# A change to a kernel

A Trainium2 kernel in raw Bass. Each change is traced through the code before it is run; then its result is given, and at the end why.

## The inputs

From the reference program:

~~~python
kernel_name = 'mk_vit_tower_postln_d1_tok_img768_r4_76e0e3'
~~~

The reference program's inputs, by name, type and shape:

~~~text
x: float32 [64, 3, 112, 112]
L0_tok_W: float32 [192, 768]
L0_attn_w_attn: float32 [192, 576]
L0_attn_b_attn: float32 [576]
L0_attn_w_proj: float32 [192, 192]
L0_attn_b_proj: float32 [192]
L0_attn_rel_emb: float32 [511, 16]
L0_ffn_Wg: float32 [8, 192]
L0_ffn_bg: float32 [8]
L0_ffn_Wqkv: float32 [576, 192]
L0_ffn_bqkv: float32 [576]
L0_ffn_Wproj: float32 [192, 192]
L0_ffn_bproj: float32 [192]
L0_ffn_A: float32 [8, 16, 192]
L0_ffn_ba: float32 [8, 16]
L0_ffn_Bm: float32 [8, 576, 16]
L0_ffn_bb: float32 [8, 576]
~~~

## The kernel

This version passes the check below. Parts that the changes do not touch are left out, as marked.

~~~python
from contextlib import ExitStack
import concourse.bass as bass
from concourse import mybir
F32 = mybir.dt.float32
BF16 = mybir.dt.bfloat16
U32 = mybir.dt.uint32
ALU = mybir.AluOpType
ACT = mybir.ActivationFunctionType
AX = mybir.AxisListType
S = 49
T = 2 * S
TILES = 32
TOK = TILES * T
NB = 128
BLOCKS = (TOK + NB - 1) // NB
E = 192
C = 96
H = 12
KX = 6
NE = 8
R = 16
ER = NE * R
PB = 64
PP = PB + S
HB = 3
HB2 = 8
AW = NB + S - 1
RING = 6 * T
LEAD = 8
XS = 5
OS = 3
VR = 6
VB = 4
SCALE = 0.25
LORA_SCALE = 2.0
EPS = 1e-5
NEG = -1e30
V0 = 384
def first_token(b):
    return NB * b
def tokens(b):
    return min(NB, TOK - NB * b)
def last_tile(b):
    return (NB * b + tokens(b) - 1) // T
def first_use(b):
    return max(0, -(-(NB * b - T + 1) // T))
def block_of(t):
    return (T * t + T - 1) // NB
CHAINS = [(1, t) for t in range(LEAD)]
# ... lines 50 to 53 left out
SLOT2 = [CHAINS.index((2, t)) for t in range(TILES)]
TAIL = SLOT1[-1] + 1
def attention_of(n):
    return CHAINS[n][0] if n < TAIL else 0
def by_slot(slots):
    return lambda n: [b for b in range(BLOCKS) if slots[b] == n]
START = [SLOT1[first_use(b)] for b in range(BLOCKS)]
DONE1 = [SLOT1[last_tile(b)] + (b == BLOCKS - 1) for b in range(BLOCKS)]
DONE2 = [SLOT2[last_tile(b)] + (b == BLOCKS - 1) for b in range(BLOCKS)]
FIRST = -3
SLOTS = max(DONE2) + 3
ROUTED = [n + 4 + (n > LEAD and attention_of(n + 5) == 2) for n in DONE1]
WORK = {n: 0.0 for n in range(-9, SLOTS)}
# ... lines 67 to 72 left out
EMBED = [max(FIRST, n - 3) for n in START]
QKV1 = [max(FIRST + 1, n - 2) for n in START]
QKV2 = [max(ROUTED[b] + 1, SLOT2[first_use(b)] - 2) for b in range(BLOCKS)]
for slots, work in ((EMBED, 13), (QKV1, 14 - 3), (QKV2, 19)):
    for n in slots:
        WORK[n] += work
def spread(slots, work, window):
    for n in slots:
        WORK[n] -= work
    best = {FIRST - 1: (0, [])}
    for b in range(BLOCKS):
        first, last = window(b)
        reached = {}
        for n in range(first, last + 1):
            cost = (WORK[n] + work) ** 2 - WORK[n] ** 2
            ways = [(c + cost + 2000 * (m == n), way + [n]) for m, (c, way) in best.items() if m <= n]
            if ways:
                reached[n] = min(ways)
        best = reached
    slots[:] = min(best.values())[1]
    for n in slots:
        WORK[n] += work
for _ in range(8):
    spread(EMBED, 13, lambda b: (max(FIRST, START[b] - 8), max(FIRST, QKV1[b] - 1)))
    spread(QKV1, 14 - 3, lambda b: (max(FIRST + 1, START[b] - 5, EMBED[b] + 1), max(FIRST + 1, START[b] - 2)))
    spread(QKV2, 19, lambda b: (ROUTED[b] + 1, max(ROUTED[b] + 1, SLOT2[first_use(b)] - 2 + (SLOT2[first_use(b)] > len(CHAINS) - 6))))
embeds = by_slot(EMBED)
turns = by_slot(QKV1)
out1 = by_slot([n + 2 for n in DONE1])
turns1 = by_slot([n + 3 for n in DONE1])
routers = by_slot(ROUTED)
qkv2s = by_slot(QKV2)
OUT2 = [n + 2 + (n + 2 in [m + 2 for m in DONE1]) for n in DONE2]
out2 = by_slot(OUT2)
norm2 = by_slot([n + (n < len(CHAINS)) for n in OUT2])
def h1_bank(n):
    return 6 if turns(n) and not qkv2s(n) else 4
def embed_bank(n):
    return 6 if turns(n) or qkv2s(n) else 5
def moves(t):
    found = []
    for s in range(2):
        at = 0
        while at < S:
            b, row = divmod(T * t + S * s + at, NB)
            k = min(NB - row, S - at)
            found.append((b, row, s, at, k))
            at += k
    return found
def moved(t):
    return 32 * sum(len(moves(u)) for u in range(t % VB, t + 1, VB))
def tiles_from(n, slots):
    return [t for t in range(TILES) if slots[block_of(t)] == n]
def attention(n):
    return CHAINS[n] if 0 <= n < len(CHAINS) else (0, 0)
def pieces(b):
    slot, n = first_token(b) % RING, tokens(b)
    head = min(n, RING - slot)
    return [(slot, 0, head)] + ([(0, head, n - head)] if n > head else [])
def build(nc, x, tok_w, w1a_in, w1b_in, add1_in, const_in, p1_in, lora_in, w2_in, b2_in, p2_in, out):
    with ExitStack() as ctx:
        def sb(name, shape, dt=F32):
            return ctx.enter_context(nc.sbuf_tensor(name, shape, dt))
        def sem(name):
            return ctx.enter_context(nc.semaphore(name))
        ps = ctx.enter_context(nc.psum_tensor("ps", [128, 8, 512], F32))
        const = sb("const", [128, 266])
        ident = const[:, 0:128]
# ... lines 141 to 146 left out
        xs = sb("xs", [128, XS, KX, NB])
# ... lines 148 to 165 left out
        class Layer:
            def __init__(self, n):
# ... lines 168 to 183 left out
                self.qk_done = sem(f"qk_done{n}")
                self.qk_ready = sem(f"qk_ready{n}")
                self.kbd_ready = sem(f"kbd_ready{n}")
                self.v_done = sem(f"v_done{n}")
                self.v_rows = sem(f"v_rows{n}")
                self.v_ready = [sem(f"v_ready{n}_{u}") for u in range(VB)]
                self.proj_done = sem(f"proj_done{n}")
                self.res_ready = sem(f"res_ready{n}")
                self.st_ready = sem(f"st_ready{n}")
                self.mv_ready = sem(f"mv_ready{n}")
                self.lnv_ready = sem(f"lnv_ready{n}")
                self.rstd_ready = sem(f"rstd_ready{n}")
                self.shift_ready = sem(f"shift_ready{n}")
                self.ln_ready = sem(f"ln_ready{n}")
        L1 = Layer(1)
        L2 = Layer(2)
        probs = [sb(f"probs{u}", [PP, H, 64]) for u in range(2)]
        pt = [sb(f"pt{u}", [PP, 6, PP]) for u in range(2)]
        mx = sb("mx", [PP, H])
        psum = sb("psum", [PP, H])
        rsum = sb("rsum", [PP, H])
        o_sb = [sb(f"o{u}", [128, E]) for u in range(OS)]
        nmax = sb("nmax", [128, BLOCKS])
        ex = sb("ex", [128, NE])
        esum = sb("esum", [128, 1])
        resum = sb("resum", [128, 1])
        top8 = sb("top8", [128, 8])
        idx8 = sb("idx8", [128, 8], U32)
# ... lines 212 to 216 left out
        scores_done = sem("scores_done")
        mx_ready = sem("mx_ready")
        sub_ready = sem("sub_ready")
        exp_ready = sem("exp_ready")
        sum_ready = sem("sum_ready")
# ... lines 222 to 237 left out
        hw_ready = sem("hw_ready")
# ... lines 239 to 242 left out
        x_loaded = [sem(f"x_loaded{u}") for u in range(XS)]
# ... lines 244 to 259 left out
        zeros_ready = sem("zeros_ready")
        block = ctx.enter_context(nc.Block())
        @block.sync
        def _(sp):
            for u in range(3):
                sp.dma_start(xs[:, 0, 2 * u:2 * u + 2], x[0, :, 2 * u:2 * u + 2]).then_inc(x0_loaded[u], 16)
            sp.dma_start(xs[:, 1], x[1]).then_inc(x_loaded[1], 16)
            sp.dma_start(w1a[:], w1a_in).then_inc(w1a_loaded, 16)
            sp.dma_start(w1b[:], w1b_in).then_inc(w1b_loaded, 16)
            sp.dma_start(add1[:], add1_in).then_inc(add1_loaded, 16)
            sp.dma_start(p1[:], p1_in).then_inc(p1_loaded, 16)
            def load_late(n):
                if n == 1:
                    sp.dma_start(lora[:], lora_in).then_inc(lora_loaded, 16)
                if n == 2:
                    sp.dma_start(w2[:], w2_in).then_inc(w2_loaded, 16)
                if n == 3:
                    sp.dma_start(b2[:], b2_in).then_inc(b2_loaded, 16)
                if n == 6:
                    sp.dma_start(p2[:], p2_in).then_inc(p2_loaded, 16)
            def place_values(L, t, slot_of):
                sp.wait_ge(v1_ready if L is L1 else L.v_rows, block_of(t) + 1)
                if t >= VB:
                    sp.wait_ge(pv_done, slot_of[t - VB] + 1)
                for b, row, s, at, k in moves(t):
                    for e in range(2):
                        sp.dma_start(L.vbd[t % VB][e * PB + at:e * PB + at + k, s].rearrange("p (u e c) -> p u e c", u=3, e=2)[:, :, e],
                                     L.vrow[b % VR][row:row + k, e * C:(e + 1) * C].rearrange("p (u c) -> p u c", u=3)).then_inc(L.v_ready[t % VB], 16)
            sp.wait_ge(zeros_ready, 2)
            for n in range(FIRST, SLOTS):
                for t in tiles_from(n - 1, QKV1):
# ... lines 291 to 294 left out
                for b in norm2(n):
                    k = tokens(b)
                    sp.wait_ge(L2.ln_ready, b + 1)
                    sp.dma_start(out[first_token(b):first_token(b) + k], o_sb[b % OS][0:k]
                                 ).then_inc(out_stored[b % OS], 16)
            for u in range(OS):
                sp.wait_ge(out_stored[u], 16 * len(range(u, BLOCKS, OS)))
        @block.gpsimd
        def _(pool):
# ... lines 304 to 315 left out
            moved_k = masks_ready, 1
            def block_diagonal(n):
                nonlocal moved_k
                layer, t = attention(n)
                if not layer:
                    return
                L, slot_of = (L1, SLOT1) if layer == 1 else (L2, SLOT2)
                pool.wait_ge(L.qk_ready, block_of(t) + 1)
                if t >= 2:
                    pool.wait_ge(scores_done, slot_of[t - 2] + 1)
                if L is L1:
                    pool.wait_ge(*upper)
                at = T * t % RING
                for e in range(2):
                    last = nc.gpsimd.tensor_scalar(L.kbd[t % 2][:, e], L.k[:, :, at:at + T], L.mask[:, e:e + 1], L.scale,
                                                   ALU.mult, ALU.mult)
                last.then_inc(L.kbd_ready, 1)
                if L is L1:
                    moved_k = L1.kbd_ready, t + 1
            def normalise(L, b, to):
                nonlocal upper
                k = tokens(b)
                pool.wait_ge(*moved_k)
                pool.wait_ge(L.rstd_ready, b + 1)
                nc.gpsimd.tensor_scalar(L.shift[0:k, b:b + 1], L.mv[0:k, b, 0:1], L.rstd[0:k, b:b + 1], -1.0,
                                        ALU.mult, ALU.mult).then_inc(L.shift_ready, 1)
                pool.wait_ge(L.shift_ready, b + 1)
                nc.gpsimd.tensor_scalar(to, L.res[b % 2][0:k], L.rstd[0:k, b:b + 1], L.shift[0:k, b:b + 1],
                                        ALU.mult, ALU.add).then_inc(L.ln_ready, 1)
                upper = L.ln_ready, b + 1
            def bias_values(b):
                nonlocal upper
                k = tokens(b)
                if b == 0:
                    pool.wait_ge(add1_loaded, 16)
                pool.wait_ge(*moved_k)
                pool.wait_ge(L1.v_rows, b + 1)
                nc.gpsimd.tensor_tensor(L1.vrow[b % VR][0:k], L1.vrow[b % VR][0:k], v_add[0:k], ALU.add
                                        ).then_inc(v1_ready, 1)
                upper = v1_ready, b + 1
            for n in (-2, -1):
                block_diagonal(n + 2)
                for b in turns(n):
                    bias_values(b)
            for n in range(SLOTS):
                for b in out1(n):
                    normalise(L1, b, h[0:tokens(b), b, :])
                for b in norm2(n):
                    if b >= OS:
                        pool.wait_ge(out_stored[b % OS], 16 * (b // OS))
                    normalise(L2, b, o_sb[b % OS][0:tokens(b)])
                block_diagonal(n + 2)
                for b in turns(n):
                    bias_values(b)
        @block.tensor
        def _(pe):
            def embed(b, bank, free, pieces=range(KX)):
                k = tokens(b)
                if free:
                    pe.wait_ge(*free)
                if b > 0:
                    pe.wait_ge(x_loaded[b % XS], 16 * ((b - 1) // XS + 1 if b % XS == 0 else b // XS + 1))
                for m in pieces:
                    if b == 0 and m % 2 == 0:
                        pe.wait_ge(x0_loaded[m // 2], 16)
                        pe.wait_ge(tokw_loaded[m // 2], 16)
                    last = nc.tensor.matmul(ps[0:k, bank, 0:E], xs[:, b % XS, m, 0:k], tokw[:, m, :],
                                            start=(m == 0), stop=(m == KX - 1))
                if m == KX - 1:
                    last.then_inc(emb_done, 1)
                return h_ready, b + 1
            def transpose_h(b, free):
                k = tokens(b)
                if free:
                    pe.wait_ge(*free)
                pe.wait_ge(h_ready, b + 1)
                if b == 0:
                    pe.wait_ge(const_loaded, 16)
                nc.tensor.transpose(ps[:, 5, 0:k], h[0:k, b, 0:128], ident[0:k, 0:k])
                nc.tensor.transpose(ps[0:64, 5, NB:NB + k], h[0:k, b, 128:E], ident[0:k, 0:k]).then_inc(htr_done, 1)
                return rest_ready, b + 1
            def project_qkv1(b, free, emptied):
# ... lines 398 to 401 left out
                def chunk(m):
                    return ps[:, 4:6, :].rearrange("p b n -> p (b n)")[:, 256 + m * NB:256 + m * NB + k]
# ... lines 404 to 416 left out
                return L1.qk_ready, b + 1
            def project_qk2(b, free):
                k, lo = tokens(b), first_token(b)
                if free:
                    pe.wait_ge(*free)
                for m in range(3):
                    cols = slice(m * 128, (m + 1) * 128)
                    nc.tensor.matmul(ps[:, 4, m * NB:m * NB + k], w2[0:C, 1, cols], h1t[0:C, 1, b % HB2, 0:k],
                                     start=True, stop=False)
                    nc.tensor.matmul(ps[:, 4, m * NB:m * NB + k], w2[:, 0, cols], h1t[:, 0, b % HB2, 0:k],
                                     start=False, stop=False)
                    last = nc.tensor.matmul(ps[:, 4, m * NB:m * NB + k], b2[:, cols], hwt[:, b % HB2, 0:k],
                                            start=False, stop=True)
                last.then_inc(L2.qk_done, 1)
                return L2.qk_ready, b + 1
            def scores(L, t, n):
                if n > 0:
                    pe.wait_ge(sub_ready, n)
                else:
                    pe.wait_ge(masks_ready, 1)
                if L is L1:
                    for half in range(2):
                        rows = slice(64 * half, 64 * half + 64)
                        nc.tensor.matmul(ps[:, half, 0:6 * S], ident2_bf[rows], causal[rows], start=True, stop=False)
                pe.wait_ge(L.kbd_ready, t + 1)
                at = T * t % RING
                for m in range(3):
                    for half in range(2):
                        for s in range(2):
                            last = nc.tensor.matmul(
                                ps[s * PB:s * PB + S, half, m * T:(m + 1) * T],
                                L.q[32 * half:32 * half + 32, m, at + s * S:at + (s + 1) * S],
                                L.kbd[t % 2][32 * half:32 * half + 32, :, m, s * S:(s + 1) * S],
                                start=(L is L2), stop=(L is L2 or m == 2))
                last.then_inc(scores_done, 1)
            def project_v(L, b, parts, free):
                k = tokens(b)
                if free:
                    pe.wait_ge(*free)
                for m, (src, w) in enumerate(parts):
                    last = nc.tensor.matmul(ps[0:k, 5, 0:E], src[:, 0:k], w[:, V0:V0 + E],
                                            start=(m == 0), stop=(m == len(parts) - 1))
                last.then_inc(L.v_done, 1)
                return L.v_rows, b + 1
            def transpose_probs(n, free):
                pf = probs[n % 2][:].rearrange("p h j -> p (h j)")
                if n > 0:
                    pe.wait_ge(yt_ready, n)
                if free:
                    pe.wait_ge(*free)
                pe.wait_ge(p_ready, n + 1)
                for half in range(2):
                    for g in range(3):
                        k = (3 * half + g) * 128
                        last = nc.tensor.transpose(ps[0:PP, 2 + half, g * PP:(g + 1) * PP], pf[:, k:k + PP],
                                                   ident[0:PP, 0:PP])
                    last.then_inc(ptr_done[half], 1)
            def weigh_values(L, t, n):
                pe.wait_ge(L.v_ready[t % VB], moved(t))
                values = L.vbd[t % VB][:].rearrange("p s (u c g) -> p s u c g", u=3, g=2)
                for half in range(2):
                    pe.wait_ge(pt_ready[half], n + 1)
                    for s in range(2):
                        for g in range(3):
                            last = nc.tensor.matmul(
                                ps[32 * g:32 * g + 32, 2, half * T + s * S:half * T + (s + 1) * S],
                                values[:, s, (3 * half + g) // 2, :, (3 * half + g) % 2],
                                pt[n % 2][:, 3 * half + g, s * PB:s * PB + S], start=True, stop=True)
                last.then_inc(pv_done, 1)
            def out_project(L, w, b, slot_of, free):
                k, lo = tokens(b), first_token(b)
                if free:
                    pe.wait_ge(*free)
                pe.wait_ge(yt_ready, slot_of[last_tile(b)] + 1)
                nc.tensor.matmul(ps[0:k, 6, 0:E], yt[0:C, 1, lo:lo + k], w[0:C, 1, :], start=True, stop=False)
                nc.tensor.matmul(ps[0:k, 6, 0:E], yt[:, 0, lo:lo + k], w[:, 0, :], start=False, stop=True
                                 ).then_inc(L.proj_done, 1)
                return L.res_ready, b + 1
            def transpose_h1(b, bank, free):
                k = tokens(b)
                if free:
                    pe.wait_ge(*free)
                pe.wait_ge(L1.ln_ready, b + 1)
                for c in range(2):
                    last = nc.tensor.transpose(ps[0:C, bank, c * NB:c * NB + k], h[0:k, b, c * C:(c + 1) * C],
                                               ident[0:k, 0:k])
                last.then_inc(h1tr_done, 1)
                return h1t_ready, b + 1
            def route(b):
                k, lo = tokens(b), first_token(b)
                if b > 0:
                    pe.wait_ge(hw_ready, b)
                pe.wait_ge(h1t_ready, b + 1)
                nc.tensor.matmul(ps[0:k, 7, 0:ER + NE], h1t[0:C, 1, b % HB2, 0:k], lora[0:C, 1, :],
                                 start=True, stop=False)
                nc.tensor.matmul(ps[0:k, 7, 0:ER + NE], h1t[0:C + 1, 0, b % HB2, 0:k], lora[:, 0, :],
                                 start=False, stop=True).then_inc(route_done, 1)
            def transpose_hw(b):
                k = tokens(b)
                pe.wait_ge(hw_ready, b + 1)
                nc.tensor.transpose(ps[0:1 + NE, 3, 128:128 + k], comb[0:k], ident[0:k, 0:k])
                nc.tensor.transpose(ps[0:ER, 3, 0:k], hw[0:k], ident[0:k, 0:k]).then_inc(hwtr_done, 1)
                return hwt_ready, b + 1
            def values2(b):
                return [(h1t[0:C, 1, b % HB2], w2[0:C, 1, :]), (h1t[:, 0, b % HB2], w2[:, 0, :]),
                        (hwt[:, b % HB2], b2[:])]
            def keep_busy(count):
                pe.wait_ge(L2.qk_ready, BLOCKS)
                for _ in range(count):
                    nc.tensor.matmul(ps[:, 4, 0:128], ident, ident, start=True, stop=True)
            LAST = len(CHAINS) - 1
            bank3 = bank4 = bank5 = bank6 = None
            for n in range(FIRST, SLOTS):
                before, u = attention(n - 1)
                for b in out1(n):
                    if b == 0:
                        pe.wait_ge(p1_loaded, 16)
                        pe.wait_ge(ones_ready, 1)
                    bank6 = out_project(L1, p1, b, SLOT1, bank6)
                bare = bool(routers(n) and not turns(n) and not qkv2s(n) and not embeds(n))
                if not bare:
                    for b in out2(n):
                        if b == 0:
                            pe.wait_ge(p2_loaded, 16)
                        if n > LAST:
                            keep_busy(2)
                        bank6 = out_project(L2, p2, b, SLOT2, bank6)
                split = bool(n <= 0 and turns(n))
                if split:
                    for b in embeds(n):
                        embed(b, 6, bank6, range(KX // 2))
                for b in turns(n):
                    bank5 = transpose_h(b, bank5)
                if split:
                    for b in embeds(n):
                        bank6 = embed(b, 6, None, range(KX // 2, KX))
                if before:
                    if n == 1:
                        pe.wait_ge(zeros_ready, 2)
                    if n == LAST:
                        keep_busy(5)
                    if n == LAST + 1:
                        keep_busy(4)
                    transpose_probs(n - 1, bank3)
                    if n >= LAST:
                        keep_busy(3)
                for b in turns1(n):
                    if h1_bank(n) == 6:
                        bank6 = transpose_h1(b, 6, bank6)
                    else:
                        bank4 = transpose_h1(b, 4, bank4)
                for b in qkv2s(n):
                    pe.wait_ge(hwt_ready, b + 1)
                    if b == 0:
                        pe.wait_ge(w2_loaded, 16)
                        pe.wait_ge(b2_loaded, 16)
                    bank5 = project_v(L2, b, values2(b), bank5)
                    bank4 = project_qk2(b, bank4)
                for b in turns(n):
                    pe.wait_ge(ht_ready, b + 1)
                    if b == 0:
                        pe.wait_ge(w1a_loaded, 16)
                        pe.wait_ge(w1b_loaded, 16)
                    bank4 = bank5 = project_qkv1(b, bank4, bank5)
                if not split:
                    for b in embeds(n):
                        if embed_bank(n) == 5:
                            bank5 = embed(b, 5, bank5)
                        else:
                            bank6 = embed(b, 6, bank6)
                if before == 1:
                    weigh_values(L1, u, n - 1)
                if before == 2:
                    weigh_values(L2, u, n - 1)
                if bare:
                    for b in out2(n):
                        if b == 0:
                            pe.wait_ge(p2_loaded, 16)
                        if n > LAST:
                            keep_busy(2)
                        bank6 = out_project(L2, p2, b, SLOT2, bank6)
                layer, t = attention(n + 1)
                fresh = bool(layer == 2 and block_of(t) in qkv2s(n))
                if layer and not fresh:
                    scores(L1 if layer == 1 else L2, t, n + 1)
                for b in routers(n):
                    bank3 = transpose_hw(b)
                for b in turns1(n):
                    if b == 0:
                        pe.wait_ge(lora_loaded, 16)
                    route(b)
                if fresh:
                    scores(L2, t, n + 1)
        @block.scalar
        def _(act):
            nc.scalar.preload_act_table_set("natural_log_exp_and_others")
            for u in range(3):
                act.dma_start(tokw[:, 2 * u:2 * u + 2], tok_w[:, 2 * u:2 * u + 2]).then_inc(tokw_loaded[u], 16)
            act.dma_start(const[:], const_in).then_inc(const_loaded, 16)
            def load_x(b):
                act.dma_start(xs[:, b % XS], x[b]).then_inc(x_loaded[b % XS], 16)
            for b in range(2, XS):
                load_x(b)
            def take_h(b, bank):
                k = tokens(b)
                act.wait_ge(emb_done, b + 1)
                nc.scalar.copy(h[0:k, b, :], ps[0:k, bank, 0:E]).then_inc(h_ready, 1)
                if b + XS < BLOCKS:
                    load_x(b + XS)
            def take_ht(b):
                k = tokens(b)
                act.wait_ge(htr_done, b + 1)
                if b >= HB:
                    act.wait_ge(L1.v_done, b - HB + 1)
                nc.scalar.copy(ht0[:, b % HB, 0, 0:k], ps[:, 5, 0:k]).then_inc(ht_ready, 1)
                for p0 in (0, 64):
                    last = nc.scalar.copy(ht0[p0:p0 + 64, b % HB, 1, 0:k], ps[0:64, 5, NB:NB + k])
                last.then_inc(rest_ready, 1)
            def take_k2(b):
                L = L2
                act.wait_ge(L.qk_done, b + 1)
                gone = last_tile(b) - RING // T
                if gone >= 0:
                    act.wait_ge(scores_done, SLOT2[gone] + 1)
                src = ps[:, 4, 0:3 * NB].rearrange("p (m n) -> p m n", m=3)
                for slot, at, k in pieces(b):
                    nc.scalar.copy(L.k[:, :, slot:slot + k], src[64:128, :, at:at + k])
            def take_q2(b):
                L = L2
                src = ps[:, 4, 0:3 * NB].rearrange("p (m n) -> p m n", m=3)
                for slot, at, k in pieces(b):
                    last = nc.scalar.activation(L.q[:, :, slot:slot + k], src[0:64, :, at:at + k], ACT.Copy,
                                                scale=SCALE)
                last.then_inc(L.qk_ready, 1)
            def exponent(n):
                act.wait_ge(sub_ready, n + 1)
                p = probs[n % 2][:, :, 0:S]
                nc.scalar.activation(p, p, ACT.Exp).then_inc(exp_ready, 1)
            def take_v(L, b, at, slot_of):
                k = tokens(b)
                act.wait_ge(L.v_done, b + 1)
                if b >= VR:
                    act.wait_ge(pv_done, slot_of[last_tile(b - VR)] + 1)
                nc.scalar.copy(L.vrow[b % VR][0:k], ps[0:k, 5, at:at + E]).then_inc(L.v_rows, 1)
            def take_pt(n):
                if n >= 2:
                    act.wait_ge(pv_done, n - 1)
                for half in range(2):
                    act.wait_ge(ptr_done[half], n + 1)
                    nc.scalar.copy(pt[n % 2][:, 3 * half:3 * half + 3, :].rearrange("p g i -> p (g i)"),
                                   ps[0:PP, 2 + half, 0:3 * PP]).then_inc(pt_ready[half], 1)
            def take_y(n, t):
                act.wait_ge(pv_done, n + 1)
                nc.scalar.copy(yt[0:C, :, T * t:T * t + T],
                               ps[0:C, 2, 0:2 * T].rearrange("p (c t) -> p c t", c=2)).then_inc(yt_ready, 1)
            def take_h1(b, bank):
                k, lo = tokens(b), first_token(b)
                act.wait_ge(h1tr_done, b + 1)
                if b >= HB2:
                    act.wait_ge(L2.qk_done, b - HB2 + 1)
                nc.scalar.copy(h1t[0:C, :, b % HB2, 0:k],
                               ps[0:C, bank, 0:2 * NB].rearrange("p (c t) -> p c t", c=2)[:, :, 0:k]
                               ).then_inc(h1t_ready, 1)
            def router_exp(b):
                k = tokens(b)
                act.wait_ge(nmax_ready, b + 1)
                nc.scalar.activation(ex[0:k], ps[0:k, 7, ER:ER + NE], ACT.Exp, bias=nmax[0:k, b:b + 1],
                                     accum_out=esum[0:k, 0:1]).then_inc(ex_ready, 1)
            def take_hw(b):
                k, lo = tokens(b), first_token(b)
                act.wait_ge(hwtr_done, b + 1)
                nc.scalar.copy(h1t[C:C + 1 + NE, 0, b % HB2, 0:k], ps[0:1 + NE, 3, 128:128 + k])
                nc.scalar.copy(hwt[:, b % HB2, 0:k], ps[0:ER, 3, 0:k]).then_inc(hwt_ready, 1)
            def inverse_deviation(L, b):
                k = tokens(b)
                act.wait_ge(L.mv_ready, b + 1)
                nc.scalar.activation(L.lnv[0:k, b:b + 1], L.mv[0:k, b, 1:2], ACT.Ln, bias=eps_col[0:k, 0:1]
                                     ).then_inc(L.lnv_ready, 1)
                act.wait_ge(L.lnv_ready, b + 1)
                nc.scalar.activation(L.rstd[0:k, b:b + 1], L.lnv[0:k, b:b + 1], ACT.Exp, scale=-0.5
                                     ).then_inc(L.rstd_ready, 1)
            for n in range(FIRST, SLOTS):
                layer, t = attention(n)
                before, u = attention(n - 1)
                for b in routers(n):
                    router_exp(b)
                for b in turns(n):
                    take_ht(b)
                if n <= 0 and turns(n):
                    for b in embeds(n):
                        take_h(b, 6)
                if before:
                    take_pt(n - 1)
                for b in turns1(n):
                    take_h1(b, h1_bank(n))
                if n == 0:
                    act.wait_ge(masks_ready, 1)
                if layer:
                    exponent(n)
                for b in norm2(n):
                    inverse_deviation(L2, b)
                for b in qkv2s(n):
                    take_v(L2, b, 0, SLOT2)
                    take_k2(b)
                    if turns(n) or embeds(n):
                        take_q2(b)
                for b in turns(n):
                    take_v(L1, b, NB, SLOT1)
                if not (n <= 0 and turns(n)):
                    for b in embeds(n):
                        take_h(b, embed_bank(n))
                if before:
                    take_y(n - 1, u)
                if not turns(n) and not embeds(n):
                    for b in qkv2s(n):
                        take_q2(b)
                for b in out1(n):
                    inverse_deviation(L1, b)
                for b in routers(n):
                    take_hw(b)
        @block.vector
        def _(dve):
            nc.vector.memset(probs[0][:], 0.0)
            for u in range(VB):
                last = nc.vector.memset(L1.vbd[u][:], 0.0)
            last.then_inc(zeros_ready, 1)
            nc.vector.memset(probs[1][:], 0.0)
            nc.vector.memset(comb[:], 1.0)
            for u in range(VB):
                last = nc.vector.memset(L2.vbd[u][:], 0.0)
            last.then_inc(zeros_ready, 1)
            nc.vector.memset(yt[C:C + 1, 0, :], 1.0)
            nc.vector.memset(h1t[C:C + 1 + NE, 0], 1.0).then_inc(ones_ready, 1)
            dve.wait_ge(zeros_ready, 2)
            dve.wait_ge(const_loaded, 16)
            dve.wait_ge(add1_loaded, 16)
            nc.vector.tensor_tensor(qk_add, qk_add, qk_bias[:, :, None].to_broadcast([128, 3, AW]), ALU.add
                                    ).then_inc(add1_ready, 1)
            dve.wait_ge(add1_ready, 1)
            score_view = ps[0:PP, 0:2, 0:6 * S].rearrange("p b (h j) -> p b h j", j=S)
            def probs_view(n):
                return probs[n % 2][:].rearrange("p (b h) j -> p b h j", b=2)[:, :, :, 0:S]
            def spread(a):
                return a[:].rearrange("p (b h) -> p b h", b=2)[:, :, :, None].to_broadcast([PP, 2, 6, S])
            def largest(n):
                dve.wait_ge(scores_done, n + 1)
                nc.vector.tensor_reduce(mx[:].rearrange("p (b h) -> p b h", b=2), score_view, AX.X, ALU.max
                                        ).then_inc(mx_ready, 1)
            def subtract(n):
                dve.wait_ge(mx_ready, n + 1)
                if n >= 2:
                    dve.wait_ge(ptr_done[1], n - 1)
                nc.vector.tensor_tensor(probs_view(n), score_view, spread(mx), ALU.subtract
                                        ).then_inc(sub_ready, 1)
            def take_qk1(b):
                dve.wait_ge(L1.qk_done, b + 1)
                dve.wait_ge(L1.v_rows, b + 1)
                gone = last_tile(b) - RING // T
                if gone >= 0:
                    dve.wait_ge(scores_done, SLOT1[gone] + 1)
                src = ps[:, 4:6, :].rearrange("p b n -> p (b n)")[:, 256:256 + 3 * NB].rearrange("p (m n) -> p m n", m=3)
                place = first_token(b) % S
                for slot, at, k in pieces(b):
                    last = nc.vector.tensor_tensor(qk1[:, :, slot:slot + k], src[:, :, at:at + k],
                                                   qk_add[:, :, place + at:place + at + k], ALU.add)
                last.then_inc(L1.qk_ready, 1)
            def sum_probs(n):
                dve.wait_ge(exp_ready, n + 1)
                nc.vector.tensor_reduce(psum[:].rearrange("p (b h) -> p b h", b=2), probs_view(n), AX.X, ALU.add
                                        ).then_inc(sum_ready, 1)
            def invert_sums(n):
                dve.wait_ge(sum_ready, n + 1)
                nc.vector.reciprocal(rsum[:], psum[:]).then_inc(rsum_ready, 1)
            def scale_probs(n):
                dve.wait_ge(rsum_ready, n + 1)
                nc.vector.tensor_tensor(probs_view(n), probs_view(n), spread(rsum), ALU.mult).then_inc(p_ready, 1)
            def add_residual(L, b):
                k = tokens(b)
                dve.wait_ge(L.proj_done, b + 1)
                if b >= 2:
                    dve.wait_ge(L.ln_ready, b - 1)
                nc.vector.tensor_tensor(L.res[b % 2][0:k], ps[0:k, 6, 0:E], h[0:k, b, :], ALU.add
                                        ).then_inc(L.res_ready, 1)
            def ln_stats(L, b):
                k = tokens(b)
                dve.wait_ge(L.res_ready, b + 1)
                nc.vector.bn_stats(L.st[0:k], L.res[b % 2][0:k]).then_inc(L.st_ready, 1)
            def ln_aggregate(L, b):
                k = tokens(b)
                dve.wait_ge(L.st_ready, b + 1)
                nc.vector.memset(L.pad[:], 0.0)
                nc.vector.bn_aggr(L.mv[0:k, b, :], L.st[0:k]).then_inc(L.mv_ready, 1)
            def router_max(b):
                k = tokens(b)
                dve.wait_ge(route_done, b + 1)
                nc.vector.tensor_reduce(nmax[0:k, b:b + 1], ps[0:k, 7, ER:ER + NE], AX.X, ALU.max,
                                        negate=True).then_inc(nmax_ready, 1)
            def combine(b):
                k = tokens(b)
# ... lines 816 to 818 left out
                nc.vector.reciprocal(resum[0:k], esum[0:k])
                nc.vector.max(top8[0:k], ex[0:k]).then_inc(router_step, 1)
                dve.wait_ge(router_step, 4 * b + 1)
                nc.vector.tensor_scalar(en[0:k], ex[0:k], resum[0:k, 0:1], LORA_SCALE, ALU.mult, ALU.mult)
                nc.vector.max_index(idx8[0:k], top8[0:k], ex[0:k]).then_inc(router_step, 1)
                dve.wait_ge(router_step, 4 * b + 2)
                nc.vector.scalar_tensor_tensor(out=pick0[0:k], in0=iota8[0:k], scalar=idx8[0:k, 0:1], in1=en[0:k],
                                               op0=ALU.is_equal, op1=ALU.mult)
                nc.vector.scalar_tensor_tensor(out=pick1[0:k], in0=iota8[0:k], scalar=idx8[0:k, 1:2], in1=en[0:k],
                                               op0=ALU.is_equal, op1=ALU.mult).then_inc(router_step, 1)
                dve.wait_ge(router_step, 4 * b + 3)
                nc.vector.tensor_tensor(comb[0:k, 1:1 + NE], pick0[0:k], pick1[0:k], ALU.add).then_inc(router_step, 1)
                dve.wait_ge(router_step, 4 * b + 4)
                nc.vector.tensor_tensor(
                    hw[0:k].rearrange("p (e r) -> p e r", e=NE),
                    ps[0:k, 7, 0:ER].rearrange("p (e r) -> p e r", e=NE),
                    comb[0:k, 1:1 + NE][:, :, None].to_broadcast([k, NE, R]), ALU.mult).then_inc(hw_ready, 1)
            for n in range(FIRST, SLOTS):
                layer, t = attention(n)
                for b in routers(n):
                    router_max(b)
                if layer:
                    largest(n)
                    subtract(n)
                for b in out1(n):
                    add_residual(L1, b)
                for b in out2(n):
                    add_residual(L2, b)
                for b in out1(n):
                    ln_stats(L1, b)
                for b in routers(n):
                    combine(b)
                for b in out1(n):
                    ln_aggregate(L1, b)
                if layer:
                    sum_probs(n)
                    invert_sums(n)
                    scale_probs(n)
                for b in out2(n):
                    ln_stats(L2, b)
                for b in out2(n):
                    ln_aggregate(L2, b)
                for b in turns(n):
                    take_qk1(b)
_INS = ['x', 'L0_tok_W', 'L0_attn_w_attn', 'L0_attn_b_attn', 'L0_attn_w_proj', 'L0_attn_b_proj', 'L0_attn_rel_emb',
        'L0_ffn_Wg', 'L0_ffn_bg', 'L0_ffn_Wqkv', 'L0_ffn_bqkv', 'L0_ffn_Wproj', 'L0_ffn_bproj', 'L0_ffn_A',
        'L0_ffn_ba', 'L0_ffn_Bm', 'L0_ffn_bb']
_OUT = ((64, 49, 192), 'float32')
def kernel(**inputs):
# ... lines 868 to 872 left out
    def zeros(*shape):
        return _np.zeros(shape, _np.float32)
# ... lines 875 to 893 left out
    for m in range(3):
        add1[64:128, m * AW:(m + 1) * AW] = _np.tile(places, (4, 1))
# ... lines 896 to 898 left out
    const[:, 128:256] = _np.tile(_np.eye(64, dtype=_np.float32), (2, 2))
# ... lines 900 to 920 left out
    for name, laid in (('x', px), ('tokw', tokw), ('w1a', w1a), ('w1b', w1b), ('add1', add1), ('const', const),
# ... lines 922 to 924 left out
        args.append(nc.dram_tensor(f"in_{name}", laid.shape, _mybir.dt.from_np(laid.dtype),
                                   kind="ExternalInput").ap())
    args.append(nc.dram_tensor("out_0", (TOK, E), _mybir.dt.from_np(_np.dtype(_OUT[1])), kind="ExternalOutput").ap())
# ... lines 928 to 931 left out
~~~

## The check

Each version is built for the chip and then run in the instruction-level simulator with its race detector on. The run must end, and the outputs must be finite and agree with the reference within bounds. A version can fail by a data race, a semaphore race, a deadlock, NaN or inf, wrong values, a read of memory that it has not written, or a refusal by the build. The simulator fills memory that was never written with NaN and refuses most reads of bytes that still belong to an earlier tile.

## Change 1, to the kernel above

~~~diff
--- before.py
+++ after.py
@@ -95,20 +95,25 @@
 for _ in range(8):
     spread(EMBED, 13, lambda b: (max(FIRST, START[b] - 8), max(FIRST, QKV1[b] - 1)))
     spread(QKV1, 14 - 3, lambda b: (max(FIRST + 1, START[b] - 5, EMBED[b] + 1), max(FIRST + 1, START[b] - 2)))
-    spread(QKV2, 19, lambda b: (ROUTED[b] + 1, max(ROUTED[b] + 1, SLOT2[first_use(b)] - 2 + (SLOT2[first_use(b)] > len(CHAINS) - 6))))
+    spread(QKV2, 19, lambda b: (ROUTED[b] + 1, max(ROUTED[b] + 1, SLOT2[first_use(b)] - 2 + (len(CHAINS) - 6 < SLOT2[first_use(b)] < len(CHAINS) - 1))))
 embeds = by_slot(EMBED)
 turns = by_slot(QKV1)
 out1 = by_slot([n + 2 for n in DONE1])
 turns1 = by_slot([n + 3 for n in DONE1])
 routers = by_slot(ROUTED)
 qkv2s = by_slot(QKV2)
-OUT2 = [n + 2 + (n + 2 in [m + 2 for m in DONE1]) for n in DONE2]
+OUT2 = [n + 2 + (n + 2 in [m + 2 for m in DONE1] + [len(CHAINS) - 2]) for n in DONE2]
 out2 = by_slot(OUT2)
 norm2 = by_slot([n + (n < len(CHAINS)) for n in OUT2])
 def h1_bank(n):
     return 6 if turns(n) and not qkv2s(n) else 4
 def embed_bank(n):
     return 6 if turns(n) or qkv2s(n) else 5
+def urgent(b):
+    return SLOT2[first_use(b)] - QKV2[b] <= 1 or b == BLOCKS - 1
+LAST = len(CHAINS) - 1
+def score_bank(n):
+    return 4 if n == LAST else 0
 def moves(t):
     found = []
     for s in range(2):
@@ -266,6 +271,7 @@
             sp.dma_start(xs[:, 1], x[1]).then_inc(x_loaded[1], 16)
             sp.dma_start(w1a[:], w1a_in).then_inc(w1a_loaded, 16)
             sp.dma_start(w1b[:], w1b_in).then_inc(w1b_loaded, 16)
+            sp.dma_start(xs[:, 2], x[2]).then_inc(x_loaded[2], 16)
             sp.dma_start(add1[:], add1_in).then_inc(add1_loaded, 16)
             sp.dma_start(p1[:], p1_in).then_inc(p1_loaded, 16)
             def load_late(n):
@@ -358,13 +364,18 @@
                 for b in turns(n):
                     bias_values(b)
             for n in range(SLOTS):
+                layer, t = attention(n + 2)
+                known = bool(layer and (QKV1 if layer == 1 else QKV2)[block_of(t)] < n)
+                if known:
+                    block_diagonal(n + 2)
                 for b in out1(n):
                     normalise(L1, b, h[0:tokens(b), b, :])
                 for b in norm2(n):
                     if b >= OS:
                         pool.wait_ge(out_stored[b % OS], 16 * (b // OS))
                     normalise(L2, b, o_sb[b % OS][0:tokens(b)])
-                block_diagonal(n + 2)
+                if not known:
+                    block_diagonal(n + 2)
                 for b in turns(n):
                     bias_values(b)
         @block.tensor
@@ -431,7 +442,11 @@
                 return L2.qk_ready, b + 1
             def scores(L, t, n):
                 if n > 0:
-                    pe.wait_ge(sub_ready, n)
+                    if n == LAST:
+                        pe.wait_ge(L2.qk_ready, BLOCKS)
+                        pe.wait_ge(L2.v_rows, BLOCKS)
+                    else:
+                        pe.wait_ge(sub_ready, n)
                 else:
                     pe.wait_ge(masks_ready, 1)
                 if L is L1:
@@ -444,7 +459,7 @@
                     for half in range(2):
                         for s in range(2):
                             last = nc.tensor.matmul(
-                                ps[s * PB:s * PB + S, half, m * T:(m + 1) * T],
+                                ps[s * PB:s * PB + S, score_bank(n) + half, m * T:(m + 1) * T],
                                 L.q[32 * half:32 * half + 32, m, at + s * S:at + (s + 1) * S],
                                 L.kbd[t % 2][32 * half:32 * half + 32, :, m, s * S:(s + 1) * S],
                                 start=(L is L2), stop=(L is L2 or m == 2))
@@ -521,10 +536,9 @@
                 return [(h1t[0:C, 1, b % HB2], w2[0:C, 1, :]), (h1t[:, 0, b % HB2], w2[:, 0, :]),
                         (hwt[:, b % HB2], b2[:])]
             def keep_busy(count):
-                pe.wait_ge(L2.qk_ready, BLOCKS)
+                pe.wait_ge(hw_ready, BLOCKS)
                 for _ in range(count):
-                    nc.tensor.matmul(ps[:, 4, 0:128], ident, ident, start=True, stop=True)
-            LAST = len(CHAINS) - 1
+                    nc.tensor.matmul(ps[:, 7, 0:128], ident, ident, start=True, stop=True)
             bank3 = bank4 = bank5 = bank6 = None
             for n in range(FIRST, SLOTS):
                 before, u = attention(n - 1)
@@ -541,7 +555,7 @@
                         if n > LAST:
                             keep_busy(2)
                         bank6 = out_project(L2, p2, b, SLOT2, bank6)
-                split = bool(n <= 0 and turns(n))
+                split = bool(n <= 1 and turns(n))
                 if split:
                     for b in embeds(n):
                         embed(b, 6, bank6, range(KX // 2))
@@ -560,6 +574,8 @@
                     transpose_probs(n - 1, bank3)
                     if n >= LAST:
                         keep_busy(3)
+                    if n == LAST - 1:
+                        scores(L2, attention(LAST)[1], LAST)
                 for b in turns1(n):
                     if h1_bank(n) == 6:
                         bank6 = transpose_h1(b, 6, bank6)
@@ -570,8 +586,11 @@
                     if b == 0:
                         pe.wait_ge(w2_loaded, 16)
                         pe.wait_ge(b2_loaded, 16)
+                    if urgent(b):
+                        bank4 = project_qk2(b, bank4)
                     bank5 = project_v(L2, b, values2(b), bank5)
-                    bank4 = project_qk2(b, bank4)
+                    if not urgent(b):
+                        bank4 = project_qk2(b, bank4)
                 for b in turns(n):
                     pe.wait_ge(ht_ready, b + 1)
                     if b == 0:
@@ -597,7 +616,7 @@
                         bank6 = out_project(L2, p2, b, SLOT2, bank6)
                 layer, t = attention(n + 1)
                 fresh = bool(layer == 2 and block_of(t) in qkv2s(n))
-                if layer and not fresh:
+                if layer and not fresh and n + 1 < LAST:
                     scores(L1 if layer == 1 else L2, t, n + 1)
                 for b in routers(n):
                     bank3 = transpose_hw(b)
@@ -615,12 +634,13 @@
             act.dma_start(const[:], const_in).then_inc(const_loaded, 16)
             def load_x(b):
                 act.dma_start(xs[:, b % XS], x[b]).then_inc(x_loaded[b % XS], 16)
-            for b in range(2, XS):
-                load_x(b)
             def take_h(b, bank):
                 k = tokens(b)
                 act.wait_ge(emb_done, b + 1)
                 nc.scalar.copy(h[0:k, b, :], ps[0:k, bank, 0:E]).then_inc(h_ready, 1)
+                if b == 0:
+                    for late in range(3, XS):
+                        load_x(late)
                 if b + XS < BLOCKS:
                     load_x(b + XS)
             def take_ht(b):
@@ -702,7 +722,7 @@
                     router_exp(b)
                 for b in turns(n):
                     take_ht(b)
-                if n <= 0 and turns(n):
+                if n <= 1 and turns(n):
                     for b in embeds(n):
                         take_h(b, 6)
                 if before:
@@ -711,25 +731,31 @@
                     take_h1(b, h1_bank(n))
                 if n == 0:
                     act.wait_ge(masks_ready, 1)
-                if layer:
+                if layer and n < LAST:
                     exponent(n)
                 for b in norm2(n):
                     inverse_deviation(L2, b)
                 for b in qkv2s(n):
-                    take_v(L2, b, 0, SLOT2)
+                    if not urgent(b):
+                        take_v(L2, b, 0, SLOT2)
                     take_k2(b)
-                    if turns(n) or embeds(n):
+                    if turns(n) or embeds(n) or urgent(b):
                         take_q2(b)
+                    if urgent(b):
+                        take_v(L2, b, 0, SLOT2)
                 for b in turns(n):
                     take_v(L1, b, NB, SLOT1)
-                if not (n <= 0 and turns(n)):
+                if not (n <= 1 and turns(n)):
                     for b in embeds(n):
                         take_h(b, embed_bank(n))
                 if before:
                     take_y(n - 1, u)
+                if n == LAST - 1:
+                    exponent(LAST)
                 if not turns(n) and not embeds(n):
                     for b in qkv2s(n):
-                        take_q2(b)
+                        if not urgent(b):
+                            take_q2(b)
                 for b in out1(n):
                     inverse_deviation(L1, b)
                 for b in routers(n):
@@ -753,20 +779,22 @@
             nc.vector.tensor_tensor(qk_add, qk_add, qk_bias[:, :, None].to_broadcast([128, 3, AW]), ALU.add
                                     ).then_inc(add1_ready, 1)
             dve.wait_ge(add1_ready, 1)
-            score_view = ps[0:PP, 0:2, 0:6 * S].rearrange("p b (h j) -> p b h j", j=S)
+            def score_view(n):
+                at = score_bank(n)
+                return ps[0:PP, at:at + 2, 0:6 * S].rearrange("p b (h j) -> p b h j", j=S)
             def probs_view(n):
                 return probs[n % 2][:].rearrange("p (b h) j -> p b h j", b=2)[:, :, :, 0:S]
             def spread(a):
                 return a[:].rearrange("p (b h) -> p b h", b=2)[:, :, :, None].to_broadcast([PP, 2, 6, S])
             def largest(n):
                 dve.wait_ge(scores_done, n + 1)
-                nc.vector.tensor_reduce(mx[:].rearrange("p (b h) -> p b h", b=2), score_view, AX.X, ALU.max
+                nc.vector.tensor_reduce(mx[:].rearrange("p (b h) -> p b h", b=2), score_view(n), AX.X, ALU.max
                                         ).then_inc(mx_ready, 1)
             def subtract(n):
                 dve.wait_ge(mx_ready, n + 1)
                 if n >= 2:
                     dve.wait_ge(ptr_done[1], n - 1)
-                nc.vector.tensor_tensor(probs_view(n), score_view, spread(mx), ALU.subtract
+                nc.vector.tensor_tensor(probs_view(n), score_view(n), spread(mx), ALU.subtract
                                         ).then_inc(sub_ready, 1)
             def take_qk1(b):
                 dve.wait_ge(L1.qk_done, b + 1)
@@ -837,13 +865,17 @@
                 layer, t = attention(n)
                 for b in routers(n):
                     router_max(b)
-                if layer:
+                if layer and n < LAST:
                     largest(n)
                     subtract(n)
+                if n == LAST - 1:
+                    largest(LAST)
+                    subtract(LAST)
                 for b in out1(n):
                     add_residual(L1, b)
-                for b in out2(n):
-                    add_residual(L2, b)
+                if n != LAST:
+                    for b in out2(n):
+                        add_residual(L2, b)
                 for b in out1(n):
                     ln_stats(L1, b)
                 for b in routers(n):
@@ -854,6 +886,9 @@
                     sum_probs(n)
                     invert_sums(n)
                     scale_probs(n)
+                if n == LAST:
+                    for b in out2(n):
+                        add_residual(L2, b)
                 for b in out2(n):
                     ln_stats(L2, b)
                 for b in out2(n):
~~~

### Trace

1. The hunks in the diff's order.
 - Constants: the QKV2 window, OUT2 with 62 added to its list, and the new `urgent`, `LAST`, `score_bank`.
 - SP loads `xs[:, 2]` and increments `x_loaded[2]`.
 - Pool may issue `block_diagonal(n + 2)` before the normalisations.
 - The last `scores` goes to banks 4 and 5 with waits on `L2.qk_ready` and `L2.v_rows`, issued in slot LAST-1.
 - `keep_busy` moves from bank 4 to bank 7 and waits on `hw_ready`.
 - `split` covers n = 1.
 - `project_qk2`/`project_v` and `take_v`/`take_q2` swap for urgent blocks.
 - ACT loads x[3], x[4] after `take_h(0)`.
 - `exponent(LAST)`, `largest(LAST)`, `subtract(LAST)` move to slot LAST-1.
 - `add_residual` moves in slot LAST.

2. Numbers. BLOCKS = 25, and block 24 holds 64 tokens. The lines that interleave CHAINS are left out. The names and TAIL fit 64 chains with layer 2's tiles 24..31 in slots 56..63, so LAST = 63. The last tiles of blocks 20..24 are 27, 28, 30, 31, 31. DONE2 = 59, 60, 62, 63, 64. `+` binds before `in`, so OUT2 = 61, 63, 64, 65, 66. norm2 falls on 62, 64, 64, 65, 66.

3. Does QKV2[24] still have a slot? SLOT2[31] = 63 and 63 < 63 is false, so the window ends at 61. With SLOT1[31] = 54, ROUTED[24] = 59 and the window is 60..61; with 55 it is 61..61. Block 23 has first use 30 (slot 62) and may go up to 61. Nothing is empty, and no QKV2 work remains at slot 62.

4. Two blocks in norm2(64). DVE makes mv for 21 in slot 63 and for 22 in slot 64; ACT takes both in slot 64 in that order, then Pool, then SP. `add_residual(22)` in DVE slot 64 waits `ln_ready >= 21`, block 20's, normalised in Pool slot 62. `add_residual(23)` in slot 65 waits for 22, from Pool slot 64. No cycle. `o_sb[0]` for block 21 waits `out_stored[0] >= 112`, seven stores.

5. x loads. `x_loaded[2]` gets 16 from SP, and later from ACT's `load_x(7)`, issued after `emb_done >= 3`. PE had already waited for 16 before embedding block 2, so the two increments are ordered. Could PE wait for x[3] before ACT issues it? ACT needs only `emb_done >= 1`, and block 0 uses `x0_loaded`. `load_x(5)` writes slot 0 after `emb_done`. Closed.

6. Pool order. `known` requires the projection's slot to be below n. `block_diagonal` then waits for `qk_ready` from slot n-1 or earlier and for `scores_done` of tile t-2, issued by PE in slot n-1 at the latest. Those streams need Pool results of older slots: DVE's `ln_ready >= b - 1` concerns block b-2. The L1 case waits `upper`, set by the previous Pool work, and a following `normalise` waits `moved_k`, updated by the moved call. The first possible trips, n = 0 and 1, have tiles 2 and 3 with QKV1 at 0 and 1, so they are not known. No new cycle.

7. `split` at n = 1. Early QKV1 slots are -2, -1, 0, 1 for blocks 0..3. `spread` charges 2000 for sharing a slot, so one embedding at most is expected there. Bank 6 was `embed_bank(1)` already. PE writes half, transposes h in bank 5, then the rest; ACT moves `take_h` right after `take_ht`, matching. PE's `transpose_probs(0)` comes after, so no opposite waits.

8. Urgent blocks. `take_h1(b)` overwrites h1t slot b%8 after `L2.qk_done >= b - 7`. That count used to cover `project_v` as well; with qk2 first it does not. Is any urgent block below 17? Middle windows end at SLOT2 minus 2, with ROUTED+1 well below (block 20: 58 - 2 = 56). Only blocks 21..24 can be urgent, and 21 + 8 = 29 exceeds 24. No overwriter exists. `project_qkv1`'s left-out waits do not matter either: QKV1 ends near slot 53, before these.

9. Last scores. PE slot 62 issues `transpose_probs(61)`, then waits qk_ready 25, v_rows 25 and kbd_ready 32. Pool makes kbd for tile 31 in its iteration 61 after `scores_done >= 62`, issued in PE slot 60. ACT's slot 61 fills q, k and v of block 24 with no need of PE slot 62. `scores_done` goes 63 then 64 in order, because `n + 1 < LAST` drops the old call and `fresh` is false. Banks 4 and 5 were last read by `take_k2`, `take_q2` and `take_v`, all covered. The left halves still go to one bank and the right to the other.

10. Does the view of 113 partitions read unwritten bytes? Scores write rows 0..48 and 64..112. Rows 49..63 of bank 4, columns 0..293, hold output of `project_qk2`. In bank 5, columns 0..191 hold V of layer 2, and L1's V is read from columns 128..319, covering up to 294. Stale finite data; the skipped rows end as pt columns 49..63, which `weigh_values` does not read. `start=True` clears bits, not data, in the Trainium skill's PSUM page.

11. DVE slot 62: `largest(62)`, `subtract(62)`, `largest(63)`, `subtract(63)`. Formerly PE's wait on sub_ready n tied `largest(n)` to a finished `subtract(n-1)`. Now `largest(63)` may write `mx` right behind `subtract(62)` reading it. Is this a race? It is a write after a read on one engine. The Trainium skill's VectorE page says the next op starts only once the pipe empties and warns of same-engine reads after writes, not this direction; an exception there concerns unheld ops. The reader is ahead in a strict FIFO, so its value is taken first. A detector stricter than that would flag it; a residual risk. The write to `probs[1]` waits `ptr_done[1] >= 62`, which PE issues before scores(63).

12. ACT slot 62: `exponent(62)`, `take_y(61)`, `exponent(63)`. `take_y` needs PE's `weigh_values(61)`, which follows scores(63) and needs ACT's earlier `take_pt(61)`. `sum_probs(62)` needs `exponent(62)` only. Counts reach 64 in order. Closed.

13. `keep_busy` on bank 7 waits `hw_ready >= 25`. That is the same release `route` uses, after router reads (part of `combine` is left out). DVE reads banks 4 and 5 meanwhile, never 7. In slot 63 `add_residual(21)` after the softmax needs PE's out-projection at the slot's head, and no PE work between needs `res_ready`.

14. Weighing. No step reached a failure. The riskiest new access is `largest(63)` overwriting `mx`, with no semaphore from `subtract(62)`; DVE issue order with the read ahead carries it. Next is bank 4/5 reuse, closed by `pe.wait_ge(L2.v_rows, BLOCKS)`. The forecast is a pass.

Verdict before the run: it passes the check (chance of passing: 79 in 100).

### Result

The version failed with a data race.

~~~text
RaceCondition: Single-core race (core 0)
WRITE(mx) without proper synchronization with prior op READ(mx) which is DVE instruction #765, but this WRITE is only synchronized with DVE instructions through #764.
Prior Instruction I-8203 : DVE TensorTensor wait:S[ptr_done1]>=61 out=[dt.float32@probs0_set:[[768, 113], [64, 12], [1, 49]]] in=[dt.float32@ps_set:[[4096, 113], [512, 2], [1, 294]], dt.float32@mx_set:[[12, 113], [1, 12], [0, 49]]] op=AluOpType.subtract  update:S[sub_ready]++1
Current Instruction I-8205 : DVE TensorReduce wait:S[scores_done]>=64 out=[dt.float32@mx_set:[[12, 113], [1, 12]]] in=[dt.float32@ps_set+2048:[[4096, 113], [512, 2], [49, 6], [1, 49]]] op=AluOpType.max axis=AxisListType.X  update:S[mx_ready]++1
~~~

## Trying a fix

Step 11 named this pair but let issue order carry it. The READ, I-8203 (#765), waits `ptr_done[1]` for 61 and is `subtract(62)`. The WRITE, I-8205, waits `scores_done` for 64 and reads at +2048, bank 4, so it is `largest(63)`. Its order reaches only #764, `largest(62)`, through `mx_ready`. Before, PE's `pe.wait_ge(sub_ready, n)` in `scores` put every `largest(n)` behind `subtract(n-1)`. The change replaced that wait for LAST, since the new score banks do not need it, although `mx` still did. A repair must order `largest(LAST)` after 63 increments of `sub_ready`. A wait in DVE does this and leaves PE free to issue the last scores early. `psum` and `rsum` need none: `rsum_ready` and `sum_ready` already cover their last readers.

~~~diff
--- before.py
+++ after.py
@@ -788,4 +788,6 @@
                 return a[:].rearrange("p (b h) -> p b h", b=2)[:, :, :, None].to_broadcast([PP, 2, 6, S])
             def largest(n):
+                if n == LAST:
+                    dve.wait_ge(sub_ready, n)
                 dve.wait_ge(scores_done, n + 1)
                 nc.vector.tensor_reduce(mx[:].rearrange("p (b h) -> p b h", b=2), score_view(n), AX.X, ALU.max
~~~

The wait for 63 is met by `subtract(62)`, which stands ahead in the same queue and needs nothing from later DVE work, so no cycle arises. It covers #765 before `mx` is rewritten. The remaining risk is a second fault behind this one: `exponent(LAST)` now precedes `take_pt(62)`, so `rsum` loses its old path through PE, but `sum_probs(63)` follows `scale_probs(62)` in DVE and `invert_sums(63)` waits for it. The left-out lines and the moved embeddings are the rest of the risk. Chance of passing: 85 in 100.

The patched version passed the check.

The run confirms that one wait on `sub_ready` supplies the missing order and that `psum` and `rsum` needed none; the patched version was not run on a chip. The patch cures the fault and adds order only for `largest(LAST)`. The early scores, banks 4 and 5 and the rest of the change stay. The try's "must" is too strict: a second `mx` buffer, written by `largest(63)` and last read by `subtract(61)`, would be another repair by reasoning, since the `sub_ready` wait in `scores` for slot 62 already covers that reader.

## Why change 1 failed

The rule comes from the message: the race detector wants a semaphore path or an explicit drain even for a write after a read on VectorE. The single buffer `mx` had such a path through PE, whose `sub_ready` wait came before the increment of `scores_done`.

Chip, not run: the VectorE page measures stale data for a read after a write, and describes a pipe flush between ops while saying an op that is not held starts earlier. Whether a chip would give wrong values for this write after a read was not tested.

The trace in hindsight. The forecast before the run was wrong. Step 11 reached the exact pair and named the lost `sub_ready` link. It then closed the question with "The reader is ahead in a strict FIFO, so its value is taken first" and kept the checker's view as a residual risk. What was assumed is that issue order satisfies the race detector. The printed kernel gave that no support: `mx_ready`, `sum_ready` and `rsum_ready` put a wait on reads after writes within DVE, and the reuse of `mx` itself was ordered by `sub_ready` through PE. The wait of `add_residual` on `ln_ready` is weaker evidence, because Pool also reads `L.res`. With a detector switched on as part of the check, a pair that nothing orders should have outweighed the pass.

Step 14 repeated the error by listing issue order as what carries the access. Step 12 closed the early `exponent(63)` by its waits and counts. It did not ask about `rsum`, whose reuse had been ordered through `take_pt`; there `sum_ready` still gives a path, and the patched version passed.

The recounted numbers hold, given the layout of CHAINS that step 2 inferred from lines left out: OUT2 of 61, 63, 64, 65, 66, the 112 on `out_stored[0]`, and the urgent blocks lying within 21..24.

To carry over. When a change drops a cross-engine wait so that work can run a slot early, list every buffer whose reuse that wait ordered indirectly, scratch such as `mx` included. Under this race detector, a write after a read on the same VectorE queue still needs a semaphore path, an explicit drain or a second buffer.
